# A change to a kernel

A Trainium2 kernel in raw Bass. Each change is traced through the code before it is run; then its result is given, and at the end why.

## The inputs

From the reference program:

~~~python
kernel_name = 'mk_prb_d1_jaxref_r4_513f70'
~~~

The reference program's inputs, by name, type and shape:

~~~text
L0_attn_x: float32 [1, 2048, 512]
L0_attn_slope_rate: float32 [16, 1, 1]
L0_attn_W_qkvu: float32 [2048, 512]
L0_attn_W_out: float32 [512, 512]
L0_ffn_w_router: float32 [512]
L0_ffn_wq: float32 [512, 2048]
L0_ffn_bq: float32 [2048]
L0_ffn_wk: float32 [512, 1024]
L0_ffn_bk: float32 [1024]
L0_ffn_wv: float32 [512, 1024]
L0_ffn_bv: float32 [1024]
L0_ffn_wo: float32 [2048, 512]
L0_ffn_w_gate: float32 [512, 2048]
L0_ffn_w_up: float32 [512, 2048]
L0_ffn_w_down: float32 [2048, 512]
L0_ffn_ln1_w: float32 [512]
L0_ffn_ln2_w: float32 [512]
~~~

## The kernel

This version passes the check below. Parts that the changes do not touch are left out, as marked.

~~~python
import concourse.bass as bass
from concourse import mybir
from contextlib import ExitStack
P = 128
N_TOK, DM = 2048, 512
NH, DH = 16, 32
NK = DM // P
GROUP = 256
G = N_TOK // GROUP
CH = GROUP // P
N_TILES = N_TOK // P
SEL = N_TOK // 8
NS = SEL // P
FH, FKV, FD = 16, 8, 128
FF = 2048
NPROJ = 8
PER_SLOT = NPROJ // CH
XT_AHEAD = 4
LN_AHEAD = 5
NX = 3
NBASE = 6
def build(nc, x, WT, WoT, s_hid, s_row, s_head, w_router, wq, bq, wk, bk, wv, bv, wo, w_gate, w_up,
# ... lines 23 to 25 left out
    V, S, T, Q = nc.vector, nc.scalar, nc.tensor, nc.gpsimd
# ... lines 27 to 32 left out
    with ctx:
        def sb(name, shape, dt=f32, c=ctx):
            return c.enter_context(nc.sbuf_tensor(name, shape, dt))
        ident = sb("ident", [P, P])
        tri = sb("tri", [P, P], bf16)
        below = sb("below", [P, P], bf16)
        above = sb("above", [P, P], bf16)
        ones_sq = sb("ones_sq", [P, P], bf16)
# ... lines 41 to 51 left out
        score_all, n_ge, n_gt, n_eq, rank, chosen, place, before = (col(N_TILES) for _ in range(8))
        stats = sb("stats", [P, NX, 6])
        mv = sb("mv", [P, NX, 2])
        chosen_b = sb("chosen_b", [P, N_TILES], bf16)
        tok2 = sb("tok2", [P, N_TILES, 2], bf16)
# ... lines 57 to 62 stand in the diff
        Woh, Wol = (sb(n, [P, NK, DM], f32r, ca) for n in ("Woh", "Wol"))
        xTh, xTl = (sb(n, [P, 2, NK, GROUP], f32r, ca) for n in ("xTh", "xTl"))
        KT, QT, UT = (sb(n, [P, 2, NK, GROUP], f32, ca) for n in ("KT", "QT", "UT"))
        VT = sb("VT", [P, 2, CH, DM], f32, ca)
        BASE = sb("BASE", [P, NBASE, DM], f32, ca)
        kh, kl, qh, ql = (sb(n, [P, NK, P], f32r, ca) for n in ("kh", "kl", "qh", "ql"))
        qdec, uo, sq = (sb(n, [P, NK, P], f32, ca) for n in ("qdec", "uo", "sq"))
        uoh, uol = (sb(n, [P, NK, P], f32r, ca) for n in ("uoh", "uol"))
        kdec = sb("kdec", [P, DM], f32, ca)
# ... lines 72 to 76 left out
        state, state_dec, kv_new = (sb(n, [P, NK, P], f32, ca) for n in ("state", "state_dec", "kv_new"))
        BM = sb("BM", [P, P], f32, ca)
# ... lines 79 to 85 left out
        one_hot = s_bc.bitcast(bf16).rearrange("p (n s) -> p n s", n=N_TILES)
        lag = R[:, 0, 0:P]
        ahead = R[:, 0, P:2 * P]
        cb = ExitStack()
# ... lines 90 to 93 left out
        tab = sb("tab", [P, NS * 2 * FD], f32, cb)
        CS = sb("CS", [P, 2, SEL], f32, cb)
        bvb = sb("bvb", [P, FKV * FD], f32, cb)
        bqk = sb("bqk", [P, FKV + FH], f32, cb)
        ln12 = sb("ln12", [P, 2, NK], f32, cb)
        causal = sb("causal", [P, 3 * P], f32, cb)
# ... lines 100 to 106 stand in the diff
        rope1, rope2 = (sb(n, [P, 2, SEL], f32, cb) for n in ("rope1", "rope2"))
        staged = sb("staged", [P, 2, 2 * SEL], f32, cb)
        SM, PR = (sb(n, [P, 3 * P], f32, cb) for n in ("SM", "PR"))
        PN = sb("PN", [P, 2, 3 * P], f32, cb)
# ... lines 111 to 117 stand in the diff
        sel_score, gate, sumsq, sd_s, r_s = (fsmall[:, 16 + 2 * n:18 + 2 * n] for n in range(5))
        scrap = staged[:, 0, :]
        def wide(w):
            return lambda i: w.rearrange("(k p) n -> p k n", p=P)[:, :, i * DM:(i + 1) * DM]
        def tall(w):
# ... lines 123 to 143 stand in the diff
        def sems(names):
            return [ctx.enter_context(nc.semaphore(n)) for n in names.split()]
        class Chain:
            def __init__(self, eng, done):
                self.eng, self.done, self.n = eng, done, 0
            def link(self, ins):
                self.n += 1
                ins.then_inc(self.done, 1)
                self.eng.wait_ge(self.done, self.n)
        x_in = sems("x_in_0 x_in_1 x_in_2")
        const_in, sbc_in, score_out = sems("const_in sbc_in score_out")
        w_raw = sems("w_raw_k w_raw_q w_raw_v w_raw_u w_raw_o")
        stored = sems("stored_even stored_odd")
        raw_in = sems("raw_in_even raw_in_odd")
        part_in, picked, scattered = sems("part_in picked scattered")
        consts, slopes_ok, iota_ok, masks_ok, tok_ok, lag_ok = sems("consts slopes_ok iota_ok masks_ok tok_ok lag_ok")
        decays_ok, dec_ok, bm_ok, causal_ok = sems("decays_ok dec_ok bm_ok causal_ok")
        w_hi, w_lo, w_lo_pool = sems("w_hi w_lo w_lo_pool")
# ... lines 162 to 175 stand in the diff
        g_ps, u_ps, sg_ok, mt_ok, mt_hi, mt_lo = sems("g_ps u_ps sg_ok mt_ok mt_hi mt_lo")
        down_ps, delta_ok = sems("down_ps delta_ok")
        def last_use(b):
            if b < 0:
                return unit_ps, 0
            k, i = order[b][0], int(order[b][1])
# ... lines 182 to 191 left out
        def _(sp):
# ... lines 193 to 201 left out
            def store(N):
                sp.wait_ge(final_ok, N + 1)
                sp.dma_start(out_t[N], R[:, N % 2, :]).then_inc(stored[N % 2], 16)
# ... lines 205 to 210 left out
            for N in slots_of_chunks:
# ... lines 212 to 214 left out
                if M < N_TILES:
                    if M + 2 < N_TILES and M + 2 > NX + 1:
                        load_x(M + 2)
                    if M % 4 == 3:
                        sp.wait_ge(score_ok, M + 1)
# ... lines 220 to 225 left out
                if N == N_TILES - CH:
                    sp.wait_ge(proj_ps, NPROJ * G)
# ... lines 228 to 231 left out
                    sp.dma_start(ln12[:, 0, :], ln1).then_inc(part_in, 16)
                    sp.dma_start(ln12[:, 1, :], ln2).then_inc(part_in, 16)
# ... lines 234 to 243 left out
        def _(act):
# ... lines 245 to 262 left out
            def evacuate(tile):
# ... lines 264 to 266 left out
                if j == 0:
# ... lines 268 to 272 left out
                    if name == "V":
                        act.wait_ge(w_lo_pool, 1), act.wait_ge(pv_ps, used), act.wait_ge(kv_ps, used)
# ... lines 275 to 280 left out
                S.activation(dst, B[2 + tile % 2][:], ACT.Silu if name in "KQ" else ACT.Copy).then_inc(proj_sb, 1)
            def split_high(N):
                act.wait_ge(proj_sb, NPROJ * (N // CH) + 4)
                act.wait_ge(s_ps, 2 * N), act.wait_ge(k_lo, N), act.wait_ge(q_lo, N)
                cols = slice(N % CH * P, (N % CH + 1) * P)
                S.activation(kh[:], KT[:, N // CH % 2, :, cols], ACT.Copy).then_inc(k_hi, 1)
                S.activation(qh[:], QT[:, N // CH % 2, :, cols], ACT.Copy).then_inc(q_hi, 1)
            def rms_sd(N):
                act.wait_ge(rms_ps, N + 1)
                act.wait_ge(final_ok, N)
                S.activation(sd_o, B[7][:, 0:1], ACT.Sqrt, scale=1.0 / DM, bias=eps_rms).then_inc(sd_o_ok, 1)
            def decay_tables(part):
# ... lines 293 to 296 left out
                if part:
# ... lines 298 to 300 left out
                    S.activation(KD[:], KD[:], ACT.Exp, scale=age).then_inc(decays_ok, 1)
            def block_hi(b):
                act.wait_ge(raw_in[b % 2], 16 * (b // 2 + 1))
                act.wait_ge(*last_use(b - 3))
                S.activation(whi[b % 3][:], raw[b % 2][:], ACT.Copy).then_inc(fw_hi, 1)
# ... lines 306 to 310 left out
            for N in slots_of_chunks:
# ... lines 312 to 330 left out
                if N + XT_AHEAD < N_TILES:
                    xt_high(N + XT_AHEAD)
                if tiles and N != -1:
                    evacuate(tiles[2])
                if N == -2:
# ... lines 336 to 341 stand in the diff
                    S.activation(sq[:], tiles4(B[4][:]), ACT.Square).then_inc(sq_ok, 1)
                    act.wait_ge(out_ps, N), act.wait_ge(uo_lo, N)
                    S.activation(uoh[:], uo[:], ACT.Copy).then_inc(uo_hi, 1)
                if tiles:
# ... lines 346 to 367 stand in the diff
                    return
                act.wait_ge(unit_ps, u + 1)
                if u >= 2:
                    act.wait_ge(staged_ok, u - 1)
                for i in range(2):
                    head = 4 * int(k[1]) + 2 * p + i + (FKV if k[0] == "Q" else 0)
# ... lines 374 to 383 left out
            def unit_high(u):
                act.wait_ge(staged_ok, u + 1)
# ... lines 386 to 395 stand in the diff
                    unit_high(u - 1)
                if u % 2:
                    block_hi(u // 2 + 3)
            unit_high(before_heads - 1)
            S.activation(gate, sel_score, ACT.Exp, scale=-1.0).then_inc(gate_ok, 1)
            for h in range(STEPS):
# ... lines 402 to 407 left out
                if 1 <= h <= FH:
                    act.wait_ge(pt_ps, h)
                    if h >= 3:
                        act.wait_ge(ot_ps, h - 2)
                    S.activation(PTh[:, (h - 1) % 2, :], B[4][:, 0:3 * P], ACT.Copy).then_inc(pt_hi, 1)
                if 2 <= h <= FH + 1:
                    act.wait_ge(ot_ps, h - 1)
# ... lines 415 to 422 stand in the diff
                    block_hi(block_of[split_after[h]])
# ... lines 424 to 430 stand in the diff
                    act.wait_ge(g_ps, m + 1)
                    if m >= 2:
                        act.wait_ge(mt_ok, m - 1)
                    S.activation(sg[:, m % 2, :], B[m % 2][:], ACT.Silu).then_inc(sg_ok, 1)
                block_hi(block_of[f"G{j}"] + 3) if block_of[f"G{j}"] + 3 < len(order) else None
                for p in range(2):
                    m = 2 * j + p
                    act.wait_ge(mt_ok, m + 1)
                    S.activation(QRh[:, 2 * m:2 * m + 2, :].rearrange("p h m -> p (h m)"), staged[:, m % 2, :],
                                 ACT.Copy).then_inc(mt_hi, 1)
# ... lines 441 to 444 left out
        def _(dve):
            ch = Chain(dve, dve_chain)
# ... lines 447 to 455 left out
            def ln_norm(M):
# ... lines 457 to 461 left out
                V.tensor_scalar(XN[:, s, :], X[:, s, :], mv[:, s, 0:1], rstd[:, s:s + 1], ALU.subtract,
                                ALU.mult).then_inc(xn_ok, 1)
            def router(M):
                dve.wait_ge(const_in, 64), dve.wait_ge(xn_ok, M + 1)
                V.tensor_tensor_reduce(out=kv_new[:].rearrange("p k m -> p (k m)"), in0=XN[:, M % NX, :], in1=wr_b[:],
                                       scale=1.0, scalar=0.0, op0=ALU.mult, op1=ALU.add,
                                       accum_out=score_all[:, M:M + 1]).then_inc(score_ok, 1)
            def xt_low(M):
                at = slice(M % CH * P, (M % CH + 1) * P)
                dve.wait_ge(xt_hi, M + 1)
                V.tensor_tensor(xTl[:, M // CH % 2, :, at], tiles4(B[5][:]), xTh[:, M // CH % 2, :, at].bitcast(f32),
                                ALU.subtract).then_inc(xt_lo, 1)
            def weights_lo(n):
# ... lines 475 to 478 left out
                V.tensor_tensor(dst, src, hi.bitcast(f32), ALU.subtract).then_inc(w_lo, 1)
            def rank_tokens(first, last):
                if first == 0:
                    dve.wait_ge(sbc_in, 16), dve.wait_ge(score_ok, N_TILES)
# ... lines 483 to 498 left out
                V.tensor_scalar(chosen_b[:], rank, float(SEL), None, ALU.is_lt).then_inc(rank_ok, 1)
            def place_tokens():
                dve.wait_ge(cnt_ps, 1), dve.wait_ge(rank_ok, 1)
                ch.link(V.tensor_copy(n_gt, B[5][:, N_TILES:2 * N_TILES]))
                ch.link(V.tensor_tensor_scan(before, n_gt, n_ge, 0.0, ALU.add, ALU.bypass))
                ch.link(V.tensor_tensor(before, before, n_gt, ALU.subtract))
                ch.link(V.tensor_tensor(place, B[5][:, 0:N_TILES], before, ALU.add))
                ch.link(V.tensor_scalar(n_eq, chosen, -float(N_TOK), float(N_TOK), ALU.mult, ALU.add))
                ch.link(V.tensor_tensor(place, place, n_eq, ALU.add))
                for n in range(N_TILES):
                    ins = V.tensor_scalar(one_hot[:, n, :], slots[:], place[:, n:n + 1], None, ALU.is_equal)
                ins.then_inc(oh_ok, 1)
            def token_indices():
                dve.wait_ge(idx_ps, 1)
                ch.link(V.tensor_copy(idx_f[:], B[5][:, 0:2 * NS]))
                for t in range(NS):
                    ins = V.scalar_tensor_tensor(out=idx[:, t:t + 1], in0=idx_f[:, 2 * t + 1:2 * t + 2],
# ... lines 516 to 537 stand in the diff
                dve.wait_ge(stored[N % 2], 16 * (N // 2))
                dve.wait_ge(base_ok, N + 1)
                V.scalar_tensor_tensor(out=R[:, N % 2, :], in0=B[7][:], scalar=r_o, in1=BASE[:, N % NBASE, :],
                                       op0=ALU.mult, op1=ALU.add).then_inc(final_ok, 1)
# ... lines 542 to 551 left out
            V.tensor_scalar(nshid, shid, -1.0, None, ALU.mult).then_inc(slopes_ok, 1)
            dve.wait_ge(iota_ok, 3)
            V.tensor_scalar(lag, lag, 0.0, None, ALU.max).then_inc(lag_ok, 1)
            for M in range(NX):
                router(M)
                dve.wait_ge(score_ok, M + 1)
            ch.link(V.memset(BM[:], 0.0))
            for r in range(4):
                V.memset(BM[DH * r:DH * r + DH, DH * r:DH * r + DH], 1.0)
            V.memset(state[:], 0.0).then_inc(bm_ok, 1)
            dve.wait_ge(bm_ok, 1)
            for N in slots_of_chunks:
                M = N + LN_AHEAD
                if M < N_TILES:
# ... lines 566 to 577 stand in the diff
                    router(M)
                    if N < 0:
                        dve.wait_ge(score_ok, M + 1)
                if N >= 0:
# ... lines 582 to 590 stand in the diff
                    weights_lo(4)
                if N == -1:
# ... lines 593 to 607 stand in the diff
                    ins = V.tensor_tensor_reduce(out=hs[:, t, :], in0=src[:, t, :], in1=src[:, t, :], scale=1.0,
                                                 scalar=0.0, op0=ALU.mult, op1=ALU.add, accum_out=sumsq[:, t:t + 1])
                ins.then_inc(var_s_ok, 1)
                dve.wait_ge(sd_s_ok, n + 2)
                ch.link(V.reciprocal(r_s, sd_s))
# ... lines 613 to 618 stand in the diff
                ch.link(V.bn_stats(stats[:, t, :], xs[:, t, :]))
            for t in range(NS):
                ins = V.bn_aggr(mv[:, t, :], stats[:, t, :])
            ins.then_inc(var_s_ok, 1)
            dve.wait_ge(sd_s_ok, 1)
            ch.link(V.reciprocal(r_s, sd_s))
# ... lines 625 to 638 stand in the diff
                    dve.wait_ge(unit_hi, u - 1), dve.wait_ge(unit_lo, u - 1)
                if k[0] == "V":
                    dve.wait_ge(unit_ps, u + 1), dve.wait_ge(part_in, 16 * 5)
                    i = int(k[1])
                    V.tensor_tensor(staged[:, u % 2, :], B[u % 2][:], bvb[:, i * DM:(i + 1) * DM], ALU.add)\
                        .then_inc(staged_ok, 1)
                    return
                dve.wait_ge(unit_b, kq_count(u)), dve.wait_ge(cs_ok, 1)
# ... lines 647 to 654 left out
                V.tensor_tensor(staged[:, u % 2, :].rearrange("p (a m) -> p a m", a=2), rope1[:], rope2[:],
                                ALU.add).then_inc(staged_ok, 1)
# ... lines 657 to 673 left out
            for h in range(STEPS):
                if h < FH:
                    dve.wait_ge(sc_ps, h + 1), dve.wait_ge(exp_ok, h)
                    for t, cols in ((0, slice(0, P)), (1, slice(P, 3 * P))):
                        ins = V.tensor_tensor_reduce(out=SM[:, cols], in0=B[2 + h % 2][:, cols], in1=causal[:, cols],
                                                     scale=1.0, scalar=-3.0e38, op0=ALU.add, op1=ALU.max,
                                                     accum_out=top[:, h % 2, t:t + 1])
# ... lines 681 to 691 stand in the diff
                        dve.wait_ge(pt_ps, h - 1)
                    ch.link(V.reciprocal(pinv[:, h % 2, :], psum_[:, h % 2, :]))
# ... lines 694 to 706 stand in the diff
            ch.link(V.tensor_scalar(gate, gate, 1.0, None, ALU.add))
            ch.link(V.reciprocal(gate, gate))
            dve.wait_ge(wo_ps, FH)
            for t in range(NS):
                ins = V.tensor_copy(ao[:, t, :], B[6 + t][:])
            ch.link(ins)
            for t in range(NS):
# ... lines 714 to 721 stand in the diff
                    dve.wait_ge(sg_ok, m + 1), dve.wait_ge(u_ps, m + 1)
                    if m >= 2:
                        dve.wait_ge(mt_hi, m - 1), dve.wait_ge(mt_lo, m - 1)
                    V.tensor_tensor(staged[:, m % 2, :], sg[:, m % 2, :], B[2 + m % 2][:], ALU.mult)\
# ... lines 726 to 735 left out
            for t in range(NS):
                V.tensor_scalar(hs[:, t, :], ao[:, t, :], gate[:, t:t + 1], None, ALU.mult).then_inc(delta_ok, 1)
        @block.gpsimd
        def _(pool):
# ... lines 740 to 745 left out
            Q.memset(ident[:], 0.0).then_inc(pool_chain, 1)
            Q.memset(tri[:], 1.0).then_inc(pool_chain, 1)
            Q.memset(below[:], 1.0).then_inc(pool_chain, 1)
            Q.memset(above[:], 1.0).then_inc(pool_chain, 1)
# ... lines 750 to 762 left out
            Q.iota(tok2[:, :, 1], pattern=[[1, N_TILES]], base=0, channel_multiplier=0,
                   allow_small_or_imprecise_dtypes=True).then_inc(tok_ok, 1)
            def base(M):
                pool.wait_ge(xn_ok, M + 1)
                pool.wait_ge(final_ok, max(M - NBASE + 1, 0))
                Q.tensor_tensor(BASE[:, M % NBASE, :], X[:, M % NX, :], XN[:, M % NX, :], ALU.add)\
                    .then_inc(base_ok, 1)
            def weights_lo(n):
                pool.wait_ge(w_hi, n + 1)
                Q.tensor_tensor(Wl[:, :, n * DM:(n + 1) * DM], raw_qkvu[n], Wh[:, :, n * DM:(n + 1) * DM].bitcast(f32),
                                ALU.subtract).then_inc(w_lo_pool, 1)
            def q_low(N):
                pool.wait_ge(q_hi, N + 1)
                Q.tensor_tensor(ql[:], QT[:, N // CH % 2, :, N % CH * P:(N % CH + 1) * P], qh[:].bitcast(f32),
                                ALU.subtract).then_inc(q_lo, 1)
            def q_decayed(N):
                pool.wait_ge(inter_ps, N), pool.wait_ge(decays_ok, 1), pool.wait_ge(proj_sb, NPROJ * (N // CH) + 4)
                Q.tensor_tensor(qdec[:], QT[:, N // CH % 2, :, N % CH * P:(N % CH + 1) * P], QD[:], ALU.mult)\
                    .then_inc(q_dec, 1)
            def state_decayed(N):
# ... lines 783 to 788 stand in the diff
            def gather():
                pool.wait_ge(idx_ok, 1)
                for t in range(NS):
                    for dst, src in ((xs[:, t, :], x), (tab[:, t * 2 * FD:(t + 1) * 2 * FD], rope)):
                        Q.indirect_dma_start(out=dst, out_offset=None, in_=src,
                                             in_offset=bass.IndirectOffsetOnAxis(ap=idx[:, t:t + 1], axis=0))\
                            .then_inc(picked, 16)
            def block_lo(b):
                pool.wait_ge(fw_hi, b + 1)
                pool.wait_ge(*last_use(b - 3))
                Q.tensor_tensor(wlo[b % 3][:], raw[b % 2][:], whi[b % 3][:].bitcast(f32), ALU.subtract)\
                    .then_inc(fw_lo, 1)
            base(0)
            base(1)
            for N in slots_of_chunks:
                if N == -2:
                    weights_lo(2)
# ... lines 806 to 825 stand in the diff
                Q.affine_select(out=causal[:, blk * P:(blk + 1) * P], in_=causal[:, blk * P:(blk + 1) * P],
                                compare_op=ALU.is_ge, fill=-1.0e38, base=0, pattern=[[-1, P]], channel_multiplier=1)\
                    .then_inc(causal_ok, 1)
            for b in range(2, len(order)):
                block_lo(b)
            for t in range(NS):
                pool.wait_ge(delta_ok, t + 1)
                Q.indirect_dma_start(out=out, out_offset=bass.IndirectOffsetOnAxis(ap=idx[:, t:t + 1], axis=0),
                                     in_=hs[:, t, :], in_offset=None, compute_op=ALU.add).then_inc(scattered, 16)
            pool.wait_ge(scattered, 16 * NS)
        @block.tensor
        def _(pe):
# ... lines 838 to 842 left out
            def transposed(M):
                pe.wait_ge(xn_ok, M + 1), pe.wait_ge(masks_ok, 1)
                pe.wait_ge(xt_lo, M), pe.wait_ge(k_dec, max(M - XT_AHEAD + 1, 0))
# ... lines 846 to 850 left out
            def project(tile, beside=nothing):
# ... lines 852 to 854 left out
                if i == 0:
                    pe.wait_ge(xt_lo, CH * (g + 1))
# ... lines 857 to 861 left out
                if tile >= 2:
                    pe.wait_ge(proj_sb, tile - 1)
                bank = B[2 + tile % 2]
                steps = 3 * NK
                for step in range(steps):
# ... lines 867 to 871 left out
                    else:
                        for m in (2 * step, 2 * step + 1):
                            half, k, n = m // steps, m % steps // 3, m % 3
                            cols = slice(lo + (2 * j + half) * P, lo + (2 * j + half + 1) * P)
# ... lines 876 to 881 left out
            def score(N, half, step):
                if step == 0:
                    if half == 0:
                        pe.wait_ge(k_hi, N + 1), pe.wait_ge(q_hi, N + 1)
                        pe.wait_ge(k_lo, N + 1), pe.wait_ge(q_lo, N + 1)
                    pe.wait_ge(masked, 4 * N + 2 * half)
# ... lines 888 to 894 left out
                if step == 3 * NK - 1:
                    ins.then_inc(s_ps, 1)
            def rms(N, step):
                if step == 2:
                    pe.wait_ge(sq_ok, N + 1), pe.wait_ge(final_ok, N), pe.wait_ge(consts, 1)
# ... lines 900 to 915 left out
            def inside(N, step):
                if step == 2:
                    pe.wait_ge(masked, 4 * N + 4)
                if step % 3 == 2:
# ... lines 920 to 925 left out
                    if j == NK - 1:
                        ins.then_inc(pv_ps, 1)
            transposed(0)
            transposed(1)
            for N in slots_of_chunks:
# ... lines 931 to 938 left out
                buf = N // CH % 2
                if tiles:
                    project(tiles[0], lambda step: score_and_rms(N, step))
# ... lines 942 to 957 stand in the diff
                    for step in range(3 * NK):
# ... lines 959 to 988 stand in the diff
            def block_ready(b):
                pe.wait_ge(fw_hi, b + 1), pe.wait_ge(fw_lo, b + 1)
            def hidden_transposed(n):
                pe.wait_ge(hs_ok, n + 1)
                pe.wait_ge(masked, 4 * N_TILES)
                if n == 0:
                    pe.wait_ge(final_ok, N_TILES)
# ... lines 996 to 1000 left out
            def pair(bank, b, p):
                for i in range(2):
                    cols = slice((2 * p + i) * P, (2 * p + i + 1) * P)
# ... lines 1004 to 1007 left out
            def unit(u):
                k, p = units[u]
                b = block_of[k]
                block_ready(b)
                if u >= 2:
                    if units[u - 2][0][0] == "V":
                        pe.wait_ge(staged_ok, u - 1)
                    else:
                        pe.wait_ge(unit_b, kq_count(u - 2))
                if k[0] == "V":
                    for n in range(NK):
                        rows = slice(p * P, (p + 1) * P)
                        ins = split_matmuls(B[u % 2][:], (HTh[:, n, rows], HTl[:, n, rows]),
                                            (whi[b % 3][:, n, :], wlo[b % 3][:, n, :]), n == 0, n == NK - 1)
                else:
                    ins = pair(B[u % 2], b, p)
                ins.then_inc(unit_ps, 1)
            pe.wait_ge(picked, 16 * 2 * NS), pe.wait_ge(masked, 4 * N_TILES)
            for half in range(2):
                for t in range(NS):
                    at = half * SEL + t * P
                    ins = T.transpose(B[2][:, at:at + P], tab[:, t * 2 * FD + half * P:t * 2 * FD + (half + 1) * P],
# ... lines 1030 to 1036 stand in the diff
                if h < FH:
                    kv = h // (FH // FKV)
                    pe.wait_ge(unit_lo, kq_unit(h)), pe.wait_ge(cs_ok, 1)
                    if h >= 2:
                        pe.wait_ge(sm_ok, h - 1)
                    for rows, width, at in ((slice(0, P), P, 0), (slice(P, SEL), SEL, P)):
# ... lines 1043 to 1048 stand in the diff
                        ins = T.transpose(B[4][:, n * P:(n + 1) * P], PN[:, (h - 1) % 2, n * P:(n + 1) * P], ident[:])
                    ins.then_inc(pt_ps, 1)
                if 2 <= h <= FH + 1:
                    g = h - 2
                    kv = g // (FH // FKV)
                    cols = slice(kv * FD, (kv + 1) * FD)
                    pe.wait_ge(pt_lo, g + 1), pe.wait_ge(ot_lo, g)
                    split_matmuls(B[5][:, 0:SEL], (Vh[:, 0, cols], Vl[:, 0, cols]),
# ... lines 1057 to 1065 stand in the diff
                    if g % 4 == 0:
                        block_ready(b)
                    pe.wait_ge(ot_lo, g + 1)
                    for t in range(NS):
                        rows = slice(t * P, (t + 1) * P)
                        ins = split_matmuls(B[6 + t][:], (OTh[:, g % 2, rows], OTl[:, g % 2, rows]),
# ... lines 1072 to 1078 stand in the diff
                    block_ready(b)
                    for p in range(2):
                        m = 2 * j + p
# ... lines 1082 to 1132 left out
~~~

## The check

Each version is built for the chip and then run in the instruction-level simulator with its race detector on. The run must end, and the outputs must be finite and agree with the reference within bounds. A version can fail by a data race, a semaphore race, a deadlock, NaN or inf, wrong values, a read of memory that it has not written, or a refusal by the build. The simulator fills memory that was never written with NaN and refuses most reads of bytes that still belong to an earlier tile.

## Change 1, to the kernel above

~~~diff
--- before.py
+++ after.py
@@ -57,6 +57,7 @@
         idx_f = sb("idx_f", [P, 2 * NS])
         idx = sb("idx", [P, NS], i32)
         wr_b = sb("wr_b", [P, DM])
+        fsmall = sb("fsmall", [P, 48])
         slots = sb("slots", [P, SEL], bf16)
         ca = ExitStack()
         Wh, Wl = (sb(n, [P, NK, 4 * DM], f32r, ca) for n in ("Wh", "Wl"))
@@ -100,7 +101,6 @@
         QRl = sb("QRl", [P, FH, SEL], f32r, cb)
         KRh, KRl = (sb(n, [P, FKV, SEL], f32r, cb) for n in ("KRh", "KRl"))
         Vh, Vl = (sb(n, [P, NS, FKV * FD], f32r, cb) for n in ("Vh", "Vl"))
-        HT = sb("HT", [P, NK, SEL], f32, cb)
         HTh, HTl = (sb(n, [P, NK, SEL], f32r, cb) for n in ("HTh", "HTl"))
         ao = sb("ao", [P, NS, DM], f32, cb)
         qb = sb("qb", [P, 2, 2, SEL], f32, cb)
@@ -111,7 +111,6 @@
         PTh, PTl = (sb(n, [P, 2, 3 * P], f32r, cb) for n in ("PTh", "PTl"))
         OTh, OTl = (sb(n, [P, 2, SEL], f32r, cb) for n in ("OTh", "OTl"))
         sg = sb("sg", [P, 2, 2 * SEL], f32, cb)
-        fsmall = sb("fsmall", [P, 48], f32, cb)
         cb.close()
         hs, xsn, xs = XX[:, 0:NS, :], XX[:, NS:2 * NS, :], XX[:, 2 * NS:, :]
         top, ntop, psum_, pinv = (fsmall[:, 4 * n:4 * n + 4].rearrange("p (a b) -> p a b", a=2) for n in range(4))
@@ -123,21 +122,24 @@
             return lambda i: w.rearrange("(h p) n -> p h n", p=P)[:, 4 * i:4 * i + 4, :]
         source = {"K": wide(wk), "V": wide(wv), "Q": wide(wq), "O": tall(wo), "G": wide(w_gate), "U": wide(w_up),
                   "D": tall(w_down)}
-        order = ["K0", "K1", "V0", "V1", "Q0", "Q1", "O0", "Q2", "O1", "Q3", "O2", "O3",
+        order = ["K0", "K1", "Q0", "V0", "V1", "Q1", "O0", "Q2", "O1", "Q3", "O2", "O3",
                  "G0", "U0", "G1", "U1", "D0", "G2", "U2", "D1", "G3", "U3", "D2", "D3"]
         block_of = {k: n for n, k in enumerate(order)}
-        units = [(k, p) for k in ("K0", "K1", "V0", "V1", "Q0", "Q1", "Q2", "Q3") for p in range(2)]
-        before_heads = 10
+        units = [(k, p) for k in ("K0", "K1", "Q0", "V0", "V1", "Q1", "Q2", "Q3") for p in range(2)]
+        before_heads = 6
         STEPS = FH + 3
-        def unit_of_step(h):
-            return before_heads + h // 2 if h % 2 == 0 and before_heads + h // 2 < len(units) else None
+        def units_of_step(h):
+            if h < 2:
+                return [before_heads + 2 * h, before_heads + 2 * h + 1]
+            u = before_heads + 3 + h // 2
+            return [u] if h % 2 == 0 and u < len(units) else []
         def kq_unit(h):
-            return 9 + h // 2 if h >= 4 else before_heads
+            return before_heads + 3 + h // 2 if h >= 4 else before_heads
         def kq_count(u):
             return sum(units[n][0][0] != "V" for n in range(u + 1))
         rank_in = {(N_TILES - 4, 0): (0, 3), (N_TILES - 4, 1): (3, 6), (N_TILES - 3, 0): (6, 9),
                    (N_TILES - 3, 1): (9, 12), (N_TILES - 2, 0): (12, 14), (N_TILES - 2, 1): (14, N_TILES)}
-        split_after = {2: "O1", 6: "Q3", 7: "O2", 11: "O3", 12: "G0", 15: "U0"}
+        split_after = {0: "O0", 2: "Q2", 5: "O1", 7: "Q3", 9: "O2", 11: "O3", 13: "G0", 15: "U0"}
         B = [ctx.enter_context(nc.psum_tensor(f"bank{i}", [P, 512], f32)) for i in range(8)]
         def tiles4(ap):
             return ap.rearrange("p (k m) -> p k m", k=4)
@@ -162,14 +164,14 @@
         var_ok, sd_ln_ok, xn_ok, score_ok, base_ok = sems("var_ok sd_ln_ok xn_ok score_ok base_ok")
         xt_ps, xt_hi, xt_lo, proj_ps, proj_sb = sems("xt_ps xt_hi xt_lo proj_ps proj_sb")
         k_hi, q_hi, k_lo, q_lo, q_dec, kt_ps, k_dec = sems("k_hi q_hi k_lo q_lo q_dec kt_ps k_dec")
-        s_ps, masked, inter_ps, kv_ps, pv_ps = sems("s_ps masked inter_ps kv_ps pv_ps")
+        s_ps, masked, inter_ps, kv_ps, kv_masked, pv_ps = sems("s_ps masked inter_ps kv_ps kv_masked pv_ps")
         state_dk, state_ok, uo_ok, sq_ok, uo_hi, uo_lo = sems("state_dk state_ok uo_ok sq_ok uo_hi uo_lo")
         rms_ps, sd_o_ok, out_ps, final_ok = sems("rms_ps sd_o_ok out_ps final_ok")
         rank_ok, cnt_ps, oh_ok, idx_ps, idx_ok = sems("rank_ok cnt_ps oh_ok idx_ps idx_ok")
         dve_chain, pool_chain = sems("dve_chain pool_chain")
         fw_hi, fw_lo = sems("fw_hi fw_lo")
         var_s_ok, sd_s_ok, hs_ok, ht_ps, tab_ps = sems("var_s_ok sd_s_ok hs_ok ht_ps tab_ps")
-        cs_ok, ht_ok, ht_hi, ht_lo = sems("cs_ok ht_ok ht_hi ht_lo")
+        cs_ok, ht_hi, ht_lo = sems("cs_ok ht_hi ht_lo")
         unit_ps, unit_b, staged_ok, unit_hi, unit_lo = sems("unit_ps unit_b staged_ok unit_hi unit_lo")
         sc_ps, sm_ok, exp_ok, pn_ok, pt_ps, pt_hi, pt_lo = sems("sc_ps sm_ok exp_ok pn_ok pt_ps pt_hi pt_lo")
         ot_ps, ot_hi, ot_lo, wo_ps, gate_ok = sems("ot_ps ot_hi ot_lo wo_ps gate_ok")
@@ -336,6 +338,8 @@
                     weights_hi(4)
                 if N == -1:
                     decay_tables(0)
+                if N >= N_TILES - CH:
+                    block_hi(N - (N_TILES - CH))
                 if N >= 0:
                     act.wait_ge(uo_ok, N + 1)
                     act.wait_ge(rms_ps, N)
@@ -346,22 +350,19 @@
                     evacuate(tiles[3])
                 if N == -1:
                     decay_tables(1)
-                if N == N_TILES - 2:
-                    block_hi(0)
-                    block_hi(1)
-            rms_sd(N_TILES - 1)
             def norm_sd(n, func_input, scale, bias):
                 S.activation(sd_s, func_input, ACT.Sqrt, scale=scale, bias=bias).then_inc(sd_s_ok, 1)
-            def scaled_transpose(n):
+            def hidden_high(n):
                 act.wait_ge(ht_ps, n + 1), act.wait_ge(part_in, 16 * 5)
-                for k in range(NK):
-                    ins = S.activation(HT[:, k, :], B[k // 2][:, (k % 2) * SEL:(k % 2 + 1) * SEL], ACT.Copy,
-                                       scale=ln12[:, n, k:k + 1])
-                ins.then_inc(ht_ok, 1)
-                act.wait_ge(ht_ok, n + 1)
                 if n:
                     act.wait_ge(unit_ps, len(units))
-                S.activation(HTh[:], HT[:], ACT.Copy).then_inc(ht_hi, 1)
+                else:
+                    act.wait_ge(final_ok, N_TILES)
+                for k in range(NK):
+                    ins = S.activation(HTh[:, k, :], B[k // 2][:, (k % 2) * SEL:(k % 2 + 1) * SEL], ACT.Copy,
+                                       scale=ln12[:, n, k:k + 1])
+                    if k % 2:
+                        ins.then_inc(ht_hi, 1)
             def unit_bias(u):
                 k, p = units[u]
                 if k[0] == "V":
@@ -386,10 +387,11 @@
                 S.activation(unit_dst(u, 0), staged[:, u % 2, :], ACT.Copy).then_inc(unit_hi, 1)
             act.wait_ge(var_s_ok, 1)
             norm_sd(0, mv[:, 0:NS, 1], 1.0, eps_ln)
+            rms_sd(N_TILES - 1)
             act.wait_ge(var_s_ok, 2)
             norm_sd(1, sumsq, 1.0 / DM, eps_rms)
+            hidden_high(0)
             block_hi(2)
-            scaled_transpose(0)
             for u in range(before_heads):
                 unit_bias(u)
                 if u:
@@ -415,8 +417,7 @@
                     if h >= 4:
                         act.wait_ge(wo_ps, h - 3)
                     S.activation(OTh[:, (h - 2) % 2, :], B[5][:, 0:SEL], ACT.Copy).then_inc(ot_hi, 1)
-                u = unit_of_step(h)
-                if u is not None:
+                for u in units_of_step(h):
                     unit_bias(u)
                     unit_high(u)
                 if h in split_after:
@@ -424,7 +425,7 @@
             block_hi(14)
             act.wait_ge(var_s_ok, 3)
             norm_sd(2, sumsq, 1.0 / DM, eps_rms)
-            scaled_transpose(1)
+            hidden_high(1)
             for j in range(4):
                 for p in range(2):
                     m = 2 * j + p
@@ -516,22 +517,17 @@
                                                  scalar=float(P), in1=idx_f[:, 2 * t:2 * t + 1], op0=ALU.mult,
                                                  op1=ALU.add)
                 ins.then_inc(idx_ok, 1)
-            def k_low(N):
-                dve.wait_ge(k_hi, N + 1)
-                V.tensor_tensor(kl[:], KT[:, N // CH % 2, :, N % CH * P:(N % CH + 1) * P], kh[:].bitcast(f32),
-                                ALU.subtract).then_inc(k_lo, 1)
             def mask(N, half):
                 dve.wait_ge(s_ps, 2 * N + half + 1), dve.wait_ge(pv_ps, N), dve.wait_ge(dec_ok, 1)
                 for b in range(2):
                     r = 2 * half + b
                     V.tensor_tensor(A[:].rearrange("p (j r) m -> p r j m", r=4)[:, r], tiles4(B[b][:]),
                                     DEC[:].rearrange("p (j r) m -> p r j m", r=4)[:, r], ALU.mult).then_inc(masked, 1)
-            def new_state(N):
-                dve.wait_ge(kv_ps, N + 1), dve.wait_ge(state_dk, N + 1), dve.wait_ge(bm_ok, 1)
-                dve.wait_ge(score_ok, min(N + LN_AHEAD + 1, N_TILES))
-                ch.link(V.tensor_tensor(kv_new[:], tiles4(B[6][:]), BM[:].unsqueeze(1).to_broadcast([P, NK, P]),
-                                        ALU.mult))
-                V.tensor_tensor(state[:], kv_new[:], state_dec[:], ALU.add).then_inc(state_ok, 1)
+            def state_part(N):
+                dve.wait_ge(kv_ps, N + 1), dve.wait_ge(bm_ok, 1)
+                dve.wait_ge(score_ok, min(N + LN_AHEAD + 1, N_TILES)), dve.wait_ge(state_ok, N)
+                V.tensor_tensor(kv_new[:], tiles4(B[6][:]), BM[:].unsqueeze(1).to_broadcast([P, NK, P]), ALU.mult)\
+                    .then_inc(kv_masked, 1)
             def final(N):
                 dve.wait_ge(out_ps, N + 1), dve.wait_ge(sd_o_ok, N + 1)
                 ch.link(V.reciprocal(r_o, sd_o))
@@ -566,12 +562,17 @@
                     ln_stats(M)
                 if (N, 0) in rank_in:
                     rank_tokens(*rank_in[N, 0])
+                if N == N_TILES - 1:
+                    place_tokens()
                 if N >= 0:
                     mask(N, 0)
+                if 0 <= N < N_TILES - 1:
                     dve.wait_ge(kt_ps, N + 1), dve.wait_ge(kv_ps, N)
                     V.tensor_tensor(kdec[:], B[5][:], KD[:], ALU.mult).then_inc(k_dec, 1)
                 if (N, 1) in rank_in:
                     rank_tokens(*rank_in[N, 1])
+                if N == N_TILES - 1:
+                    token_indices()
                 if M < N_TILES:
                     ln_norm(M)
                     dve.wait_ge(state_ok, max(N, 0))
@@ -582,9 +583,8 @@
                     mask(N, 1)
                     if N >= 1:
                         final(N - 1)
-                    new_state(N)
-                if -1 <= N < N_TILES - 1:
-                    k_low(N + 1)
+                    if N < N_TILES - 1:
+                        state_part(N)
                 if N + XT_AHEAD < N_TILES:
                     xt_low(N + XT_AHEAD)
                 if N == -2:
@@ -593,15 +593,10 @@
                     dve.wait_ge(decays_ok, 1), dve.wait_ge(masks_ok, 3)
                     V.tensor_tensor(DEC[:], DEC[:], tri[:].unsqueeze(1).to_broadcast([P, NH, P]), ALU.mult)\
                         .then_inc(dec_ok, 1)
-                if N == N_TILES - 1:
-                    place_tokens()
                 if N >= 0:
                     at = slice(N % CH * P, (N % CH + 1) * P)
                     dve.wait_ge(pv_ps, N + 1), dve.wait_ge(uo_hi, N), dve.wait_ge(uo_lo, N)
                     V.tensor_tensor(uo[:], tiles4(B[4][:]), UT[:, N // CH % 2, :, at], ALU.mult).then_inc(uo_ok, 1)
-            token_indices()
-            final(N_TILES - 1)
-            dve.wait_ge(final_ok, N_TILES), dve.wait_ge(stored[0], 8 * N_TILES), dve.wait_ge(stored[1], 8 * N_TILES)
             dve.wait_ge(picked, 16 * 2 * NS)
             def normed(n, src):
                 for t in range(NS):
@@ -613,6 +608,12 @@
                 for t in range(NS):
                     ins = V.tensor_scalar(hs[:, t, :], src[:, t, :], r_s[:, t:t + 1], None, ALU.mult)
                 ins.then_inc(hs_ok, 1)
+            def hidden_low(n):
+                for k in range(NK):
+                    dve.wait_ge(ht_hi, NK // 2 * n + k // 2 + 1)
+                    V.scalar_tensor_tensor(out=HTl[:, k, :], in0=B[k // 2][:, (k % 2) * SEL:(k % 2 + 1) * SEL],
+                                           scalar=ln12[:, n, k:k + 1], in1=HTh[:, k, :].bitcast(f32), op0=ALU.mult,
+                                           op1=ALU.subtract).then_inc(ht_lo, 1)
             def low_of(dst, src, high, done):
                 V.tensor_tensor(dst, src, high.bitcast(f32), ALU.subtract).then_inc(done, 1)
             for t in range(NS):
@@ -625,14 +626,15 @@
             for t in range(NS):
                 ch.link(V.tensor_scalar(xsn[:, t, :], xs[:, t, :], mv[:, t, 0:1], r_s[:, t:t + 1], ALU.subtract,
                                         ALU.mult))
+            normed(0, xsn)
+            final(N_TILES - 1)
             for t in range(NS):
-                ch.link(V.tensor_tensor_reduce(out=hs[:, t, :], in0=xsn[:, t, :], in1=wr_b[:], scale=1.0, scalar=0.0,
+                ch.link(V.tensor_tensor_reduce(out=ao[:, t, :], in0=xsn[:, t, :], in1=wr_b[:], scale=1.0, scalar=0.0,
                                                op0=ALU.mult, op1=ALU.add, accum_out=sel_score[:, t:t + 1]))
-            normed(0, xsn)
             dve.wait_ge(tab_ps, 1)
             V.tensor_copy(CS[:].rearrange("p a m -> p (a m)"), B[2][:]).then_inc(cs_ok, 1)
-            dve.wait_ge(ht_hi, 1)
-            low_of(HTl[:], HT[:], HTh[:], ht_lo)
+            dve.wait_ge(final_ok, N_TILES), dve.wait_ge(stored[0], 8 * N_TILES), dve.wait_ge(stored[1], 8 * N_TILES)
+            hidden_low(0)
             def stage(u):
                 k, p = units[u]
                 if u >= 2:
@@ -681,11 +683,6 @@
                     ch.link(ins)
                     V.tensor_scalar(ntop[:, h % 2, :], top[:, h % 2, :], -(float(FD) ** -0.5), None, ALU.mult)\
                         .then_inc(sm_ok, 1)
-                if 1 <= h <= FH:
-                    dve.wait_ge(pt_hi, h)
-                    if h >= 3:
-                        dve.wait_ge(ot_ps, h - 2)
-                    low_of(PTl[:, (h - 1) % 2, :], B[4][:, 0:3 * P], PTh[:, (h - 1) % 2, :], pt_lo)
                 if h < FH:
                     dve.wait_ge(exp_ok, h + 1)
                     if h >= 2:
@@ -694,13 +691,17 @@
                     for t, cols in ((0, slice(0, P)), (1, slice(P, 3 * P))):
                         ins = V.tensor_scalar(PN[:, h % 2, cols], PR[:, cols], pinv[:, h % 2, t:t + 1], None, ALU.mult)
                     ins.then_inc(pn_ok, 1)
+                if 1 <= h <= FH:
+                    dve.wait_ge(pt_hi, h)
+                    if h >= 3:
+                        dve.wait_ge(ot_ps, h - 2)
+                    low_of(PTl[:, (h - 1) % 2, :], B[4][:, 0:3 * P], PTh[:, (h - 1) % 2, :], pt_lo)
                 if 2 <= h <= FH + 1:
                     dve.wait_ge(ot_hi, h - 1)
                     if h >= 4:
                         dve.wait_ge(wo_ps, h - 3)
                     low_of(OTl[:, (h - 2) % 2, :], B[5][:, 0:SEL], OTh[:, (h - 2) % 2, :], ot_lo)
-                u = unit_of_step(h)
-                if u is not None:
+                for u in units_of_step(h):
                     stage(u)
                     unit_low(u)
             dve.wait_ge(gate_ok, 1)
@@ -714,8 +715,7 @@
                 ins = V.tensor_tensor(xs[:, t, :], xsn[:, t, :], ao[:, t, :], ALU.add)
             ch.link(ins)
             normed(1, xs)
-            dve.wait_ge(ht_hi, 2)
-            low_of(HTl[:], HT[:], HTh[:], ht_lo)
+            hidden_low(1)
             for j in range(4):
                 for p in range(2):
                     m = 2 * j + p
@@ -783,6 +783,13 @@
                 pool.wait_ge(state_ok, N), pool.wait_ge(bm_ok, 1)
                 Q.tensor_tensor(state_dec[:], state[:], bdec.unsqueeze(2).to_broadcast([P, NK, P]), ALU.mult)\
                     .then_inc(state_dk, 1)
+            def new_state(N):
+                pool.wait_ge(kv_masked, N + 1), pool.wait_ge(state_dk, N + 1)
+                Q.tensor_tensor(state[:], kv_new[:], state_dec[:], ALU.add).then_inc(state_ok, 1)
+            def k_low(N):
+                pool.wait_ge(k_hi, N + 1)
+                Q.tensor_tensor(kl[:], KT[:, N // CH % 2, :, N % CH * P:(N % CH + 1) * P], kh[:].bitcast(f32),
+                                ALU.subtract).then_inc(k_lo, 1)
             def uo_low(N):
                 pool.wait_ge(uo_hi, N + 1), pool.wait_ge(out_ps, N)
                 Q.tensor_tensor(uol[:], uo[:], uoh[:].bitcast(f32), ALU.subtract).then_inc(uo_lo, 1)
@@ -806,20 +813,25 @@
                     weights_lo(3)
                 if N >= 1:
                     uo_low(N - 1)
+                if N >= 0 and N < N_TILES - 1:
+                    q_decayed(N + 1)
                 if -1 <= N < N_TILES - 1:
-                    if N == -1:
-                        q_low(N + 1)
-                    q_decayed(N + 1)
-                    if N >= 0:
-                        q_low(N + 1)
-                    state_decayed(N + 1)
+                    q_low(N + 1)
+                    k_low(N + 1)
+                if N == -1:
+                    q_decayed(0)
                 if N + XT_AHEAD < N_TILES:
                     base(N + XT_AHEAD)
+                if N >= 0 and N < N_TILES - 1:
+                    new_state(N)
+                if -1 <= N < N_TILES - 1:
+                    state_decayed(N + 1)
                 if N == N_TILES - 2:
                     block_lo(0)
-                    block_lo(1)
+                if N == N_TILES - 1:
+                    gather()
             uo_low(N_TILES - 1)
-            gather()
+            block_lo(1)
             Q.memset(causal[:], 0.0).then_inc(causal_ok, 1)
             pool.wait_ge(causal_ok, 1)
             for blk in (0, 2):
@@ -942,16 +954,25 @@
                 else:
                     for step in range(3 * NK):
                         score_and_rms(N, step)
-                pe.wait_ge(xt_lo, min(N + XT_AHEAD, N_TILES))
-                for k in range(NK):
-                    ins = T.transpose(B[5][:, k * P:(k + 1) * P], KT[:, buf, k, N % CH * P:(N % CH + 1) * P], ident[:])
-                ins.then_inc(kt_ps, 1)
+                if N < N_TILES - 1:
+                    pe.wait_ge(xt_lo, min(N + XT_AHEAD, N_TILES))
+                    for k in range(NK):
+                        ins = T.transpose(B[5][:, k * P:(k + 1) * P], KT[:, buf, k, N % CH * P:(N % CH + 1) * P],
+                                          ident[:])
+                    ins.then_inc(kt_ps, 1)
                 pe.wait_ge(q_dec, N + 1), pe.wait_ge(state_ok, N), pe.wait_ge(bm_ok, 1)
                 pe.wait_ge(uo_ok, N), pe.wait_ge(sq_ok, N)
                 for j in range(NK):
                     ins = T.matmul(B[4][:, j * P:(j + 1) * P], state[:, j, :], qdec[:, j, :], start=j == 0,
                                    stop=False, skip_group_check=True)
                 ins.then_inc(inter_ps, 1)
+                if N == N_TILES - 1:
+                    pe.wait_ge(oh_ok, 1)
+                    for t in range(NS):
+                        for n in range(N_TILES):
+                            ins = T.matmul(B[5][:, 2 * t:2 * t + 2], one_hot[:, n, t * P:(t + 1) * P], tok2[:, n, :],
+                                           start=n == 0, stop=n == N_TILES - 1)
+                    ins.then_inc(idx_ps, 1)
                 if tiles:
                     project(tiles[1], lambda step: score(N, 1, step))
                 else:
@@ -959,30 +980,26 @@
                         score(N, 1, step)
                 if N >= 1:
                     project_out(N - 1)
-                pe.wait_ge(k_dec, N + 1), pe.wait_ge(proj_sb, NPROJ * (N // CH) + 6)
-                for j in range(NK):
-                    cols = slice(j * P, (j + 1) * P)
-                    ins = T.matmul(B[6][:, cols], kdec[:, cols], VT[:, buf, N % CH, cols], start=True, stop=True)
-                ins.then_inc(kv_ps, 1)
+                pe.wait_ge(proj_sb, NPROJ * (N // CH) + 6)
+                if N < N_TILES - 1:
+                    pe.wait_ge(k_dec, N + 1), pe.wait_ge(kv_masked, N)
+                    for j in range(NK):
+                        cols = slice(j * P, (j + 1) * P)
+                        ins = T.matmul(B[6][:, cols], kdec[:, cols], VT[:, buf, N % CH, cols], start=True, stop=True)
+                    ins.then_inc(kv_ps, 1)
                 if N + XT_AHEAD < N_TILES:
                     transposed(N + XT_AHEAD)
-                if N == N_TILES - 1:
-                    pe.wait_ge(rank_ok, 1), pe.wait_ge(tok_ok, 1)
-                    T.matmul(B[5][:, 0:N_TILES], above[:], chosen_b[:], start=True, stop=True)
-                    T.matmul(B[5][:, N_TILES:2 * N_TILES], ones_sq[:], chosen_b[:], start=True, stop=True)\
-                        .then_inc(cnt_ps, 1)
                 if tiles:
                     project(tiles[2], lambda step: inside(N, step))
                     project(tiles[3])
                 else:
                     for step in range(3 * NK):
                         inside(N, step)
-            pe.wait_ge(oh_ok, 1)
-            for t in range(NS):
-                for n in range(N_TILES):
-                    ins = T.matmul(B[5][:, 2 * t:2 * t + 2], one_hot[:, n, t * P:(t + 1) * P], tok2[:, n, :],
-                                   start=n == 0, stop=n == N_TILES - 1)
-            ins.then_inc(idx_ps, 1)
+                if N == N_TILES - 2:
+                    pe.wait_ge(rank_ok, 1), pe.wait_ge(tok_ok, 1), pe.wait_ge(k_dec, N + 1)
+                    T.matmul(B[5][:, 0:N_TILES], above[:], chosen_b[:], start=True, stop=True)
+                    T.matmul(B[5][:, N_TILES:2 * N_TILES], ones_sq[:], chosen_b[:], start=True, stop=True)\
+                        .then_inc(cnt_ps, 1)
             for step in range(3 * NK):
                 score_and_rms(N_TILES, step)
             project_out(N_TILES - 1)
@@ -1030,7 +1047,7 @@
                                       ident[:])
             ins.then_inc(tab_ps, 1)
             hidden_transposed(0)
-            pe.wait_ge(ht_hi, 1), pe.wait_ge(ht_lo, 1)
+            pe.wait_ge(ht_hi, NK // 2), pe.wait_ge(ht_lo, NK)
             for u in range(before_heads):
                 unit(u)
             for h in range(STEPS):
@@ -1043,6 +1060,10 @@
                         ins = split_matmuls(B[2 + h % 2][:, at:at + width], (QRh[:, h, rows], QRl[:, h, rows]),
                                             (KRh[:, kv, 0:width], KRl[:, kv, 0:width]), True, True)
                     ins.then_inc(sc_ps, 1)
+                for u in units_of_step(h):
+                    unit(u)
+                if h == 2:
+                    pe.wait_ge(unit_lo, before_heads + 4)
                 if 1 <= h <= FH:
                     pe.wait_ge(pn_ok, h), pe.wait_ge(pt_lo, h - 1)
                     for n in range(3):
@@ -1057,9 +1078,6 @@
                                   (PTh[:, g % 2, 0:SEL], PTl[:, g % 2, 0:SEL]), True, False)
                     split_matmuls(B[5][:, P:SEL], (Vh[:, 1, cols], Vl[:, 1, cols]),
                                   (PTh[:, g % 2, SEL:], PTl[:, g % 2, SEL:]), False, True).then_inc(ot_ps, 1)
-                u = unit_of_step(h)
-                if u is not None:
-                    unit(u)
                 if h >= 3:
                     g = h - 3
                     b = block_of[f"O{g // 4}"]
@@ -1072,7 +1090,7 @@
                                             (whi[b % 3][:, g % 4, :], wlo[b % 3][:, g % 4, :]), g == 0, g == FH - 1)
                     ins.then_inc(wo_ps, 1)
             hidden_transposed(1)
-            pe.wait_ge(ht_hi, 2), pe.wait_ge(ht_lo, 2)
+            pe.wait_ge(ht_hi, NK), pe.wait_ge(ht_lo, 2 * NK)
             def gate_up(j):
                 for k, done, first in (("G", g_ps, 0), ("U", u_ps, 2)):
                     b = block_of[f"{k}{j}"]
~~~

### Trace

**1. Hunks, in order.**
- `fsmall` moves from `cb` to `ctx`; `HT` is dropped.
- `order` and `units` put Q0 before V0, V1; `before_heads` becomes 6; `units_of_step`, `kq_unit` and `split_after` are new.
- `kv_masked` is added, `ht_ok` removed.
- ScalarE: `block_hi(0)` at N=14, `block_hi(1)` at N=15; `hidden_high` writes `HTh` from B0/B1; `rms_sd(15)` follows `norm_sd(0)`.
- VectorE: `k_low` and the state add leave; `state_part` writes `kv_new`; `place_tokens` and `token_indices` move into N=15; `kdec` stops at 14; new `hidden_low`; `final(15)` follows `normed(0)`; scrap output goes to `ao`; the `stored` wait and the `PTl` split move later.
- GpSimd: gains `new_state` and `k_low`; `gather` at N=15; `block_lo(1)` after the loop.
- TensorE: B5 transposes and B6 matmuls stop at 14; count matmuls end N=14; index matmuls sit in N=15; new `ht_*` counts; units precede the B4 transposes.

**2. State chain.** Can `kv_new`, `state` or B6 be overwritten early?
- `router(M)` and `state_part(N)` both wait `state_ok, N`, raised by `new_state(N-1)`, the reader of `kv_new`.
- `new_state(N)` waits `kv_masked, N + 1`, behind `kv_ps, N + 1`. The Trainium skill (TensorE: Matmul & The Clock Gate) states that matmuls complete in program order, so the B4 matmuls reading `state` are done.
- `state_dk, N + 1` covers the other reader; B6 is rewritten after `kv_masked, N`.
- `state_ok`, `kv_ps`, `k_dec` now end at 15. The largest printed waits are 15, 14 and 15. `used` in `evacuate` is left out.
- Both GpSimd additions use SBUF operands only.

**3. Cycle through the GpSimd queue?** `new_state(N)` now stands behind `k_low(N+1)`, which needs `split_high(N+1)`, hence `s_ps` 2N+2. `state_ok` N+1 is needed only in trip N+1 (the B4 matmuls, `router`, `state_part`) and by `state_decayed(N+1)`, which follows it. `base(N+4)` needs `xn_ok` N+5, raised in VectorE trip N-1. No wait points forward. `kl` is rewritten only after `k_hi`, which follows `s_ps, 2 * N`.

**4. B5 at the end.**
- The transposes at N=14 wait `xt_lo` 16. Without `transposed`, the previous kv matmul's wait on `k_dec` 14 protects them.
- The count matmuls wait `k_dec` 15 and `rank_ok` 1, raised at `rank_in[14, 1]`.
- `place_tokens` opens VectorE trip 15 and needs only `cnt_ps`, issued after `inside(14)`, which needs `masked` 60.
- The index matmuls wait `oh_ok`, after both chained B5 reads. Group t=0 ends before group t=1 starts, so the second `start` harms nothing.
- `token_indices` needs the waits before the B4 matmuls: `q_dec` 16, `state_ok` 15, `uo_ok` 15, `sq_ok` 15, all from trip 14, and `bm_ok` 1, raised before the loop.

**5. Early gather.** `xs` is `XX[:, 4:6]`; its earlier names are left out. Possible last readers are `transposed(15)`, `router(15)` and `base(14)`, `base(15)`.
- `idx_ok` follows `idx_ps`, which follows `q_dec` 16 from `q_decayed(15)`, three trips after `base(15)`. The Trainium skill (GPSIMD Engine Reference) says an instruction completes when all eight cores are done, each core taking its share in sequence, so the `base` reads are over.
- TensorE and VectorE readers precede `idx_ps` and `idx_ok` on their own engines.
- `uo_low(14)` precedes `gather`, so `project_out(14)` is not held.
- What `tab` overlays depends on lines 90 to 93, left out.

**6. Tail order.** VectorE: `uo`(15), `picked` 64, `var_s_ok` 1. ScalarE: `norm_sd(0)`, then `rms_sd(15)` (`rms_ps` 16, `final_ok` 15), then `var_s_ok` 2. VectorE `normed(0)` gets `sd_s_ok` 2, then `final(15)` gets `out_ps` 16 and `sd_o_ok` 16. Each wait has an earlier producer.
- `sd_s`, `r_s` and `sumsq` are now written while `ca` is live; `fsmall` in `ctx` keeps them apart.
- `ao` is written after the wait on `out_ps` 16, so all phase-one TensorE reads are over. `ao` is not read before the later `tensor_copy`.
- `gate` reads `sel_score` after `staged_ok` 6, behind the chained reduces.

**7. Hidden split.** Do ScalarE and VectorE meet in one bank? The Trainium skill (PSUM — Partial Sum Buffer) counts read against read as a collision. `ht_hi` rises after k=1 (B0 done) and k=3 (B1 done). `hidden_low(0)` waits 1, 1, 2, 2; `hidden_low(1)` waits 3, 3, 4, 4. Each bank is read by VectorE only after ScalarE leaves it.
- TensorE waits (2, 4), then (4, 8), matching the totals.
- The instruction has one PSUM input; `ln12` is covered through `part_in` 80 on ScalarE.
- For n=1, `unit_ps` 16 guards `HTh` and, through `ht_hi`, `HTl`. For n=0, `final_ok` 16 guards the overlay.

**8. Units.** K0 0-1, K1 2-3, Q0 4-5, V0 6-7, V1 8-9, Q1 10-11, Q2 12-13, Q3 14-15. Steps issue h0: 6, 7; h1: 8, 9; h2: 10; h4: 11; up to h12: 15.
- `kq_unit`: h<4 gives 6 (all K, heads 0-3); h=4 gives 11 (unit 10); h=14 gives 16 (unit 15). Each unit is issued two steps earlier.
- TensorE's first read of `Vh` is at h=2, behind `unit_lo, before_heads + 4` = 10.
- Banks: unit 6 waits `unit_b` 5, unit 7 waits 6; units 8 to 11 wait `staged_ok` 7 to 10; unit 12 waits `unit_b` 7.
- `staged_ok` 7 and 8 come from VectorE step 0, which needs only `unit_ps` 8. `unit_lo` 10 comes from step 1, needing `pt_ps` 1, issued in TensorE step 1.

**9. Weight blocks.** `block_hi` runs 0, 1, 2, then 3, 4, 5 at u=1, 3, 5, then 6 to 13 at h=0, 2, 5, 7, 9, 11, 13, 15, then 14: in sequence.
- Slot free: 6 needs V0 (h0), 7 V1 (h1), 8 Q1 (h4), 9 O0 (h6), 10 Q2 (h8), 11 O1 (h10), 12 Q3 (h12), 13 O2 (h14).
- First use: O0 h3, Q2 h6, O1 h7, Q3 h10, O2 h11, O3 h15; every split lies between release and use.
- The body of `last_use` and the `raw_in` loads are left out.

**10. Moved `PTl` split.** It keeps `pt_hi, h` and `ot_ps, h - 2`. `pn_ok` h+1 now comes first and needs `exp_ok` h+1 and `pt_ps` h-1, neither dependent on `pt_lo` h.

**11. Weighing.** No printed count disagrees and no cycle appears. The riskiest new access is the early `gather` into `xs` and `tab`, closed for `xs` by `pool.wait_ge(idx_ok, 1)` behind `pe.wait_ge(q_dec, N + 1)`; next is the shared reading of B0/B1, closed by `dve.wait_ge(ht_hi, ...)`. The open risk lies in the unseen overlay and `last_use`. The version is expected to pass.

Verdict before the run: it passes the check (chance of passing: 72 in 100).

### Result

The version passed the check.

## Why change 1 passed

A near version failed with a data race:

~~~text
PsumBankConflict: PSUM bank conflict (core 0): DVE READ(bank0) and the earlier Activation READ(bank0) both use PSUM bank 0, partitions 0-31, and nothing orders them: the earlier instruction is Activation instruction #211 and engine DVE is only synchronized with Activation instructions through #210.
Prior Instruction I-830 : ACT Activation out=[dt.float32r@HTh_set+256:[[1024, 128], [1, 256]]] in=[dt.float32@bank0_set+256:[[512, 128], [1, 256]], 0, dt.float32@ln12_set+1:[[8, 128], [1, 1]], 0] func=ActivationFunctionType.Copy  update:S[ht_hi]++1
[cut]
~~~

From that version to this one:

~~~diff
--- before.py
+++ after.py
@@ -360,6 +360,8 @@
                     act.wait_ge(final_ok, N_TILES)
                 for k in range(NK):
-                    S.activation(HTh[:, k, :], B[k // 2][:, (k % 2) * SEL:(k % 2 + 1) * SEL], ACT.Copy,
-                                 scale=ln12[:, n, k:k + 1]).then_inc(ht_hi, 1)
+                    ins = S.activation(HTh[:, k, :], B[k // 2][:, (k % 2) * SEL:(k % 2 + 1) * SEL], ACT.Copy,
+                                       scale=ln12[:, n, k:k + 1])
+                    if k % 2:
+                        ins.then_inc(ht_hi, 1)
             def unit_bias(u):
                 k, p = units[u]
@@ -609,5 +611,5 @@
             def hidden_low(n):
                 for k in range(NK):
-                    dve.wait_ge(ht_hi, NK * n + k + 1)
+                    dve.wait_ge(ht_hi, NK // 2 * n + k // 2 + 1)
                     V.scalar_tensor_tensor(out=HTl[:, k, :], in0=B[k // 2][:, (k % 2) * SEL:(k % 2 + 1) * SEL],
                                            scalar=ln12[:, n, k:k + 1], in1=HTh[:, k, :].bitcast(f32), op0=ALU.mult,
@@ -1046,5 +1048,5 @@
             ins.then_inc(tab_ps, 1)
             hidden_transposed(0)
-            pe.wait_ge(ht_hi, NK), pe.wait_ge(ht_lo, NK)
+            pe.wait_ge(ht_hi, NK // 2), pe.wait_ge(ht_lo, NK)
             for u in range(before_heads):
                 unit(u)
@@ -1089,5 +1091,5 @@
                     ins.then_inc(wo_ps, 1)
             hidden_transposed(1)
-            pe.wait_ge(ht_hi, 2 * NK), pe.wait_ge(ht_lo, 2 * NK)
+            pe.wait_ge(ht_hi, NK), pe.wait_ge(ht_lo, 2 * NK)
             def gate_up(j):
                 for k, done, first in (("G", g_ps, 0), ("U", u_ps, 2)):
~~~

The most fragile new place is the hidden split: ScalarE (`hidden_high`) and VectorE (`hidden_low`) now both read B0 and B1, which TensorE filled. With `B[k // 2]`, k=0 and k=1 are columns 0:256 and 256:512 of one bank. The Trainium skill (PSUM — Partial Sum Buffer) gives the rule: two engines on one bank and quadrant collide, read against read included, even at disjoint columns. The message applies the same rule.

In the near version `ht_hi` rose after every k, and `dve.wait_ge(ht_hi, NK * n + k + 1)` released VectorE at value 1, after k=0 only. The message names I-830, reading `bank0_set+256` with `ln12_set+1`, which is k=1 of n=0, as Activation #211, while VectorE was synchronized only through #210. The VectorE reader is likely k=0 of `hidden_low(0)`; its line is cut.

Here `if k % 2: ins.then_inc(ht_hi, 1)` raises the count only when ScalarE has finished a whole bank. `dve.wait_ge(ht_hi, NK // 2 * n + k // 2 + 1)` then waits 1, 1, 2, 2 and 3, 3, 4, 4, so VectorE reads each bank only after ScalarE's last read of it. A run on the chip: not run.

The trace in hindsight. Step 7 closed the risk that the near version shows; step 11 ranked it second.

False steps, none changing the outcome:
- Step 1: `kq_unit` and `split_after` are changed, not new, and `place_tokens` already stood in trip 15; it moved to the head of that trip.
- Step 2, "15, 14 and 15": `state_part(14)` waits `kv_ps, N + 1` = 15, so 15, 15, 15.
- Step 4, `place_tokens` "needs only `cnt_ps`": it also waits `rank_ok, 1`.
- Step 8, step 0 "needs only `unit_ps` 8": it also waits `sc_ps` 1 and `exp_ok` 1, among others.

Step 5 guessed the extent and earlier names of `XX`; steps 5 to 7 rested on unseen overlays, step 9 on `last_use`, step 2 on `used`. The pass settles these for the simulator only.

To carry over. When a change makes ScalarE and VectorE read slices of the same PSUM tile, map each slice to its bank and quadrant and check that the semaphore value the second engine waits for is reached only after the first engine's last access to that bank and quadrant.
